# A change to a kernel

A Trainium2 kernel in raw Bass. Each change is traced through the code before it is run; then its result is given, and at the end why.

## The inputs

From the reference program:

~~~python
kernel_name = 'mk_xattn_ffn_d1_seqx_r4_aa7a8a'
~~~

The reference program's inputs, by name, type and shape:

~~~text
x: float32 [4, 512, 512]
ctx_2048: float32 [4, 512, 512]
L0_xattn_ln_w: float32 [512]
L0_xattn_ln_b: float32 [512]
L0_xattn_wq: float32 [2048, 512]
L0_xattn_wq_scale: float32 []
L0_xattn_q_in_scale: float32 [512]
L0_xattn_wqx: float32 [2048, 512]
L0_xattn_wqx_scale: float32 []
L0_xattn_qx_in_scale: float32 [512]
L0_xattn_wk: float32 [1024, 512]
L0_xattn_wk_scale: float32 []
L0_xattn_k_in_scale: float32 [512]
L0_xattn_wv: float32 [1024, 512]
L0_xattn_wv_scale: float32 []
L0_xattn_v_in_scale: float32 [512]
L0_xattn_w_kv_x: float32 [2048, 512]
L0_xattn_qln_w: float32 [128]
L0_xattn_qln_b: float32 [128]
L0_xattn_kln_w: float32 [128]
L0_xattn_kln_b: float32 [128]
L0_xattn_qxln_w: float32 [128]
L0_xattn_qxln_b: float32 [128]
L0_xattn_kxln_w: float32 [128]
L0_xattn_kxln_b: float32 [128]
L0_xattn_wproj: float32 [512, 4096]
L0_xattn_proj_w_scale: float32 []
L0_xattn_proj_in_scale: float32 []
L0_xattn_proj_smooth: float32 [4096]
L0_ffn_wq_gate: int32 [1408, 512]
L0_ffn_s_gate: float32 [1408]
L0_ffn_wq_up: int32 [1408, 512]
L0_ffn_s_up: float32 [1408]
L0_ffn_wq_down: int32 [512, 1408]
L0_ffn_s_down: float32 [512]
~~~

## The kernel

This version passes the check below. Parts that the changes do not touch are left out, as marked.

~~~python
from contextlib import ExitStack
import numpy as np
import concourse.bass as bass
from concourse import mybir
F32 = mybir.dt.float32
BF16 = mybir.dt.bfloat16
I16 = mybir.dt.int16
I32 = mybir.dt.int32
ALU = mybir.AluOpType
ACT = mybir.ActivationFunctionType
AX_X = mybir.AxisListType.X
P = 128
B, T, DM = 4, 512, 512
NTOK = B * T
G, D = 8, 128
HPG = 2
NH = G * HPG
CH = DM // P
TT = T // P
HID = 1408
HC = HID // P
SETS = 4
GW = 8 * D
STAGE_SIZE = 4 * DM
HEADS = 2 * HPG
UNITS = HEADS * TT
TILES = 2 * TT
EPS = 1e-5
# ... lines 29 to 31 left out
KEEP4 = 24.0
MAX_BINADE = 256.0
PP_BUFS = 4
# ... lines 35 to 44 stand in the diff
                  ("s_gate", HC), ("s_up", HC), ("proj_in", 1), ("proj_w", 1)):
    COLS[_name] = (sum(n for _, n in COLS.values()), _n)
NCOLS = sum(n for _, n in COLS.values())
# ... lines 48 to 54 stand in the diff
    with stack:
        def sb(name, shape, dt):
            return stack.enter_context(nc.sbuf_tensor(name, shape, dt))
        def psum(name):
            return stack.enter_context(nc.psum_tensor(name, [P, 512], F32))
        def sem(name):
            return stack.enter_context(nc.semaphore(name))
        wide = sb("wide", [P, 65536], BF16)
        local = sb("local", [P, 38720], BF16)
        v_hi = sb("v_hi", [P, 2, 2, TT, D + 2], BF16)
        rsmooth = sb("rsmooth", [P, 2 * HEADS * D], F32)
# ... lines 66 to 68 left out
        ident = sb("ident", [P, P], F32)
        col = sb("col", [P, NCOLS], F32)
        wscale = sb("wscale", [P, CH * 8], F32)
        qscaled = sb("qscaled", [P, 6], F32)
        pscale = sb("pscale", [P, 1], F32)
        centre = sb("centre", [P, 8], F32)
        minus_half = sb("minus_half", [P, TT], F32)
# ... lines 76 to 82 stand in the diff
        r_sum = sb("r_sum", [P, 4], F32)
        sq_sum = sb("sq_sum", [P, 2, 4], F32)
        head_rstd = sb("head_rstd", [P, 2, 4], F32)
        class Carve:
            def __init__(self, region):
                self.region, self.at = region, 0
            def __call__(self, shape, dt):
                n = int(np.prod(shape)) * (2 if dt in (F32, I32) else 1)
                v = self.region[:, self.at:self.at + n]
                self.at += n
                if dt != BF16:
                    v = v.bitcast(dt)
                if len(shape) == 1:
                    return v
                names = "abcde"[:len(shape)]
                return v.rearrange(f"p ({' '.join(names)}) -> p {' '.join(names)}",
                                   **{k: s for k, s in zip(names[1:], shape[1:])})
        def c_(name, i=0, n=1):
            at = COLS[name][0] + i
            return col[:, at:at + n]
        carve = Carve(wide)
        xq = carve([SETS, CH, NTOK], BF16)
        ctx_hi = carve([CH, NTOK], BF16)
        ctx_lo = carve([CH, NTOK], BF16)
        PART, PAR = CH * GW, 2 * CH * GW
        w_bf = carve([2 * PAR], BF16)
        carve = Carve(wide)
        heads_in = carve([G, HEADS, T], BF16)
        wgu = carve([CH, 2 * HID], BF16)
        wd = carve([HC, DM], BF16)
        x_res = carve([TT, DM], F32)
        carve.at = 2 * CH * NTOK + SETS * CH * NTOK + PAR - G * HEADS * DM
        wp = carve([G * HEADS, DM], BF16)
        stage = carve([2, STAGE_SIZE], F32)
        carve = Carve(stage.rearrange("p a b -> p (a b)").bitcast(BF16))
# ... lines 118 to 133 stand in the diff
        v_lo = carve([2, 2, TT, D], BF16)
        pp = carve([PP_BUFS, 2, T], BF16)
        p_exp = carve([2, T], F32)
        y = carve([2, T], BF16)
        carve.at += T
        summed = carve([T], BF16)
# ... lines 140 to 143 left out
        sq = carve([3, D + 2], F32)
        qk_full = carve([2, T], F32)
        carve = Carve(local)
        x1 = carve([2 * TT * DM], F32)
        z3 = carve([TT, DM], F32)
        y_out = carve([2, DM], F32)
        sdown = carve([DM], F32)
        h_hi = carve([HC, T], BF16)
        h_lo = carve([HC, T], BF16)
        zt_hi = carve([CH, T], BF16)
        zt_lo = carve([CH, T], BF16)
        ps_s = [psum(f"ps_s{i}") for i in range(2)]
        ps_pj = [psum(f"ps_pj{i}") for i in range(2)]
        ps_qt = psum("ps_qt")
# ... lines 158 to 163 stand in the diff
        def raw(c):
            return w_raw[:, bass.ds((c % 2) * GW, GW)]
        waited_act = sem("waited_act")
        waited_dve = sem("waited_dve")
        waited_sp = sem("waited_sp")
        smooth_in = sem("smooth_in")
        smooth_ready = sem("smooth_ready")
        cols_in = sem("cols_in")
        ident_zero = sem("ident_zero")
        ones_set = sem("ones_set")
        const_ready = sem("const_ready")
        scales_ready = sem("scales_ready")
        x_loaded = sem("x_loaded")
        ctx_loaded = sem("ctx_loaded")
        ctx_hi_done = sem("ctx_hi_done")
# ... lines 179 to 194 stand in the diff
        proj_done = sem("proj_done")
        sq_done = sem("sq_done")
# ... lines 197 to 218 left out
        heads_stored = sem("heads_stored")
# ... lines 220 to 239 left out
        out_stored = [sem(f"out_stored{i}") for i in range(2)]
# ... lines 241 to 252 left out
        QT_SLOTS = (10, 12, 14)
# ... lines 254 to 256 left out
        SUMS_LAG, SCALE_LAG, SCALE_PIECES, W_HI_LAG, W_LO_LAG = 2, 6, 2, 10, 11
# ... lines 258 to 267 left out
        EARLY_TILES, EARLY_FIRST = 3, SLOTS + 3
        EARLY_STEP = -(-EARLY_TILES * G * HEADS // (SLOTS + TAIL - EARLY_FIRST))
# ... lines 270 to 277 left out
        def tile_at(slot, lag, first, last):
            k, odd = divmod(slot - lag - 1, 2)
            n = GROUP_TILES - TILES if last else GROUP_TILES
            return [k] if not odd and k < n and (k >= 0 or not first) else []
        def turn_at(slot, lag, first, last):
            n = GROUP_TILES // TT - (2 if last else 0)
            at = [divmod(slot - lag - first_slot, 2 * TT) for first_slot in QT_SLOTS]
            return [(q, j) for j, (q, rest) in enumerate(at) if rest == 0 and q < n and (q >= 0 or not first)]
        def prep_at(slot, lag, last):
            return [c for c in range(CH) if PREP_FIRST + PREP_STEP * c + lag == slot and not last]
# ... lines 288 to 293 stand in the diff
        GROUP_TURNS = 3 * GROUP_TILES // TT
        def quad_place(q):
            return (q // 2 + 1) % 2, q % 2
        def smooth_rows_of(group_index, head):
            return rsmooth[:, bass.ds((group_index % 2) * (HEADS * D) + head * D, D)]
        def tile_bank(i, t):
            return START_BANKS[i % len(START_BANKS)] if at_start(t) else ps_pj[i % 2]
        def stage_pieces(wp_d, wg_d, wu_d, wd_d):
# ... lines 302 to 310 left out
            for r in range(0, HC, ROWS):
                rows = slice(r, min(r + ROWS, HC))
                pieces.append((v[:, rows], wd[:, rows], -128.0))
            return pieces
        def early_piece(n):
            r = EARLY_ROW + n * (GW // DM)
            rows = slice(r, r + GW // DM)
            return w_proj.rearrange("(f p) n -> p f n", p=P)[:, rows], wp[:, rows]
# ... lines 319 to 348 stand in the diff
                    sp.wait_ge(stage_done, n - 1)
                rows, width = src.shape[1], src.shape[2]
# ... lines 351 to 353 left out
            def group(g, first, last):
                for slot in slots(last):
                    for c in prep_at(slot, -PREP_FIRST, last):
                        sp.wait_ge(w_loaded, 16 * (CH * g + CH + c + FREE))
                        sp.wait_ge(w_ready, CH * g + CH + c - 1 + W_FREE)
                        src = wg_chunks[bass.ds(g + 1, 1), c].rearrange("o p n -> (o p) n")
                        sp.dma_start(raw(c), src).then_inc(w_loaded, 16)
                    if slot == SMOOTH_SLOT and not last:
                        sp.wait_ge(y_done, SLOTS * g + UNIT_FREE)
                        sp.dma_start(rsmooth[:, bass.ds(((g + 1) % 2) * (HEADS * D), HEADS * D)],
                                     smooth_rows[:, bass.ds((g + 1) * (HEADS * D), HEADS * D)]).then_inc(smooth_in, 16)
                    for u in unit_at(slot, TURN_LAG, first):
                        sp.wait_ge(plo_done, SLOTS * g + u + 1)
                        sp.sem_inc(waited_sp, 1)
                        if not first or u >= PT_BUFS:
                            sp.wait_ge(pv_done, SLOTS * g + u - PT_BUFS + 1)
                            sp.sem_inc(waited_sp, 1)
                        sp.dma_start_transpose(pt[:, u % PT_BUFS], pp[:, u % PP_BUFS].rearrange("p h t -> p (h t)"))\
                            .then_inc(pt_landed[u % PT_BUFS], 16)
                    for H in head_at(slot, HEAD_LAG, first):
                        sp.wait_ge(heads_done, GROUP_HEADS * g + H + 1)
                        sp.sem_inc(waited_sp, 1)
                        if H % HEADS == 0:
                            sp.wait_ge(heads_stored, 16 * B * g + 16 * (H // HEADS + FREE))
                            sp.sem_inc(waited_sp, 1)
                        sp.dma_start_transpose(heads_t[:, H % HEADS].rearrange("p (q s) -> p q s", s=P), heads_n[:, H % 2])\
                            .then_inc(turned[H % 2], 16)
                    for H in head_at(slot, STORE_LAG, first):
                        if H % HEADS == HEADS - 1:
# ... lines 383 to 385 left out
                            sp.dma_start(dst.rearrange("o p n -> (o p) n"), heads_t.rearrange("p h t -> p (h t)"))\
                                .then_inc(heads_stored, 16)
                    if last and slot in EARLY_SLOTS:
                        n = EARLY_SLOTS.index(slot)
                        if n == 0:
                            sp.wait_ge(w_ready, CH * G + W_FREE)
                        sp.wait_ge(w_loaded, 16 * (CH * G + n + FREE))
# ... lines 393 to 395 left out
                        sp.dma_start(raw(n).rearrange("p (r w) -> p r w", w=DM), src).then_inc(w_loaded, 16)
# ... lines 397 to 400 left out
                    if last and slot == HEADS_SLOT:
                        sp.wait_ge(heads_stored, 16 * (B * (G - 1) + 1 + FREE))
                        sp.dma_start(heads_in.rearrange("p g h t -> p g (h t)"),
                                     heads_dram[0].rearrange("g p n -> p g n")).then_inc(heads_back, 16)
                        sp.dma_start(x_res[:], x_tiles[0]).then_inc(x_back, 16)
# ... lines 406 to 411 left out
            sp.wait_ge(heads_done, B * HEADS * G)
            sp.dma_start(sdown[:], s_down).then_inc(sdown_in, 16)
            def store(b, tt):
                sp.wait_ge(out_ready, TT * b + tt + 1)
                dst = out_tiles[b, tt] if isinstance(b, int) else out_tiles[bass.ds(b, 1), tt].rearrange("o p d -> (o p) d")
                sp.dma_start(dst, y_out[:, tt % 2]).then_inc(out_stored[tt % 2], 16)
            sp.wait_ge(heads_stored, 16 * (B * G + FREE))
            with sp.Fori(1, B) as b:
                sp.wait_ge(pj_done, TT * b)
                sp.dma_start(heads_in.rearrange("p g h t -> p g (h t)"),
                             heads_dram[bass.ds(b, 1)].rearrange("o g p n -> p (o g) n")).then_inc(heads_back, 16)
                sp.wait_ge(x1_done, TT * b)
                sp.dma_start(x_res[:], x_tiles[bass.ds(b, 1)].rearrange("o p t d -> (o p) t d")).then_inc(x_back, 16)
# ... lines 425 to 428 left out
            for stored in out_stored:
                sp.wait_ge(stored, 16 * (B * TT // 2 + FREE))
        @block.tensor
# ... lines 432 to 444 stand in the diff
            def project(b, i, half, par, t):
                c0 = i % TT
                tok = slice(b * T + c0 * P, b * T + (c0 + 1) * P)
                dst = tile_bank(i, t)
                if half == 0 and at_start(t):
# ... lines 450 to 474 left out
            def turn_qk(q, j, n, tiles):
# ... lines 476 to 478 left out
                h = HEAD_OF_TURN[j]
                for i in range(TT):
# ... lines 481 to 500 stand in the diff
                        b, cross = u // UNITS, u // TT % HEADS // HPG
                        pe.wait_ge(pt_landed[u % PT_BUFS], 16 * SLOTS // PT_BUFS * g + 16 * (u // PT_BUFS + 1))
                        pe.wait_ge(y_done, SLOTS * g + u - 1 + UNIT_FREE)
                        acc = ps_o[u % 2][:, 0:D + 1]
                        for tc in range(TT):
                            vh, vl = v_hi[:, b % 2, cross, tc, 0:D + 1], v_lo[:, b % 2, cross, tc]
# ... lines 507 to 526 left out
                    if last and slot >= EARLY_FIRST:
# ... lines 528 to 533 left out
                        at = EARLY_STEP * (slot - EARLY_FIRST)
                        for n in range(at, min(at + EARLY_STEP, EARLY_TILES * G * HEADS)):
                            out_matmul(EARLY_BANKS[n // (G * HEADS)], n // (G * HEADS), n % (G * HEADS))
                    k, half = slot // 2, slot % 2
                    if k < (GROUP_TILES - TILES if last else GROUP_TILES):
# ... lines 539 to 544 stand in the diff
                group(g, False, False)
            group(G - 1, False, True)
            def out_projection(b):
                pe.wait_ge(clipped, b + 1)
                for tt in range(TT):
                    if tt >= 2:
                        pe.wait_ge(x1_done, TT * b + tt - 1)
# ... lines 552 to 558 stand in the diff
                    for c in range(CH):
                        last = tr(ps_zt[tt % 2][:, c * P:(c + 1) * P], z3[:, tt, c * P:(c + 1) * P], ident[:])
# ... lines 561 to 590 left out
            with pe.Fori(1, B) as b:
# ... lines 592 to 594 left out
                gate_up(b)
            down(B - 1, False)
# ... lines 597 to 628 stand in the diff
                a(sq[:, :, 0:D], tile_bank(i, t)[:, 0:3 * D].rearrange("p (h d) -> p h d", h=3), ACT.Square).then_inc(sq_done, 1)
            def v_part(b, i, t):
                a(v_hi[:, b % 2, i // TT, i % TT, 0:D], tile_bank(i, t)[:, 3 * D:4 * D], ACT.Copy).then_inc(vhi_done, 1)
            def head_norm(i, t, turns):
                act.wait_ge(vlo_done, t + 1)
                act.wait_ge(rstd_done, t + 1)
                if not isinstance(t, int) or t >= TILES:
# ... lines 636 to 645 left out
            def qk_high(q, j, n):
                act.wait_ge(qt_done, n + 1)
                b, cross = quad_place(q)
                w, bias = qk_columns(q, j)
                a(qk_hi[:, b, cross, HEAD_OF_TURN[j]], ps_qt[:], ACT.Identity, bias=bias, scale=w)
            def qk_whole(q, j, n):
                if not isinstance(n, int) or n >= 2:
                    act.wait_ge(qklo_done, n - 1)
                w, bias = qk_columns(q, j)
                a(qk_full[:, (q + j) % 2], ps_qt[:], ACT.Identity, bias=bias, scale=w).then_inc(full_done, 1)
# ... lines 656 to 683 stand in the diff
                rows, width = src.shape[1], src.shape[2]
                raw = stage[:, n % 2, 0:rows * width].bitcast(src.dtype).rearrange("p (r w) -> p r w", w=width)
                a(dst, raw, ACT.Copy, bias=offset).then_inc(stage_done, 1)
            def group(g, first, last):
                for slot in slots(last):
                    for k in tile_at(slot, SQ_LAG, first, last):
# ... lines 690 to 706 left out
                    if last and slot - CONVERT_LAG in EARLY_SLOTS:
                        n = EARLY_SLOTS.index(slot - CONVERT_LAG)
                        act.wait_ge(w_loaded, 16 * (CH * G + n + 1 + FREE))
                        src, dst = early_piece(n)
                        a(dst, raw(n).rearrange("p (r w) -> p r w", w=DM), ACT.Copy).then_inc(early_done, 1)
# ... lines 712 to 723 left out
            def finish(b):
# ... lines 725 to 728 left out
                def h_part(m):
                    act.wait_ge(hid_done, HC * b + m + 1)
                    a(h_hi[:, m], hid[:, m % 2], ACT.Copy).then_inc(hhi_done, 1)
                for m in range(HC):
# ... lines 733 to 735 left out
                    a(silu[:, m % 2], ps_pj[m % 2][:], ACT.Silu, scale=c_("s_gate", m)).then_inc(silu_done, 1)
# ... lines 737 to 739 left out
            with act.Fori(0, B) as b:
                finish(b)
        @block.gpsimd
        def _(pool):
            nc.gpsimd.memset(ident[:], 0.0).then_inc(ident_zero, 1)
            pool.wait_ge(ident_zero, 1)
            nc.gpsimd.affine_select(out=ident[:], in_=ident[:], compare_op=ALU.not_equal, fill=1.0, base=0,
# ... lines 747 to 793 stand in the diff
            def qk_rest(q, j, n):
                pool.wait_ge(full_done, n + 1)
                b, cross = quad_place(q)
                h = HEAD_OF_TURN[j]
                tt_(qk_lo[:, b, cross, h], qk_full[:, (q + j) % 2], qk_hi[:, b, cross, h], ALU.subtract)\
                    .then_inc(qklo_done, 1)
            for i in range(TILES):
# ... lines 801 to 806 left out
            def group(g, first, last):
                for slot in slots(last):
                    for q, j in turn_at(slot, REST_LAG, first, last):
                        qk_rest(q, j, GROUP_TURNS * g + 3 * (2 + q) + j)
                    for u in unit_at(slot, LO_LAG, first):
                        pool.wait_ge(exp_done, SLOTS * g + u + 1)
                        tt_(pp[:, u % PP_BUFS, 1], p_exp[:, u % 2], pp[:, u % PP_BUFS, 0], ALU.subtract)\
                            .then_inc(plo_done, 1)
                    for k in tile_at(slot, VAR_LAG, first, last):
                        head_power(tile_place(k)[1], GROUP_TILES * g + TILES + k)
            group(0, True, False)
            with pool.Fori(1, G - 1) as g:
# ... lines 819 to 825 stand in the diff
        @block.vector
# ... lines 827 to 843 stand in the diff
                v.tensor_scalar(qscaled[:, k:k + 1], c_(name), factor, None, ALU.mult)
# ... lines 845 to 850 stand in the diff
                sets = slice(s * CH, (s + 1) * CH)
                v.tensor_tensor(ln_scale[:, sets], c_("ln_w", 0, CH), rscale[:, sets], ALU.mult)
                v.tensor_tensor(ln_bias[:, sets], c_("ln_b", 0, CH), rscale[:, sets], ALU.mult)
            for k, s in ((0, 0), (1, 0), (2, 2), (3, 3), (4, 1), (5, 1)):
                last = v.tensor_scalar(wscale[:].rearrange("p (c k) -> p c k", k=8)[:, :, k], c_("in_scale", s * CH, CH),
                                       c_("w_scale", s), None, ALU.mult)
            last.then_inc(scales_ready, 1)
            dve.wait_ge(scales_ready, 1)
            def weight_sums(c, count):
                dve.wait_ge(w_loaded, 16 * (count + FREE))
                v.tensor_reduce(w_sum[:].rearrange("p (s k) -> p s k", s=2)[:, :, 0:3],
                                raw(c).rearrange("p (s k d) -> p s k d", s=2, k=4)[:, :, 0:3], AX_X, ALU.add).then_inc(w_step, 1)
                dve.wait_ge(w_step, 2 * count - 1)
                v.tensor_tensor(w_mean[:], w_sum[:], centre[:], ALU.mult).then_inc(w_step, 1)
            def weight_scale(c, piece, count):
                if piece == 0:
                    dve.wait_ge(w_step, 2 * count)
                n = 8 // SCALE_PIECES
                for k in range(n * piece, min(n * (piece + 1), 7)):
                    head = raw(c)[:, k * D:(k + 1) * D]
                    last = v.tensor_scalar(head, head, w_mean[:, k:k + 1], wscale[:, 8 * c + k:8 * c + k + 1],
                                           ALU.subtract, ALU.mult)
                if piece == SCALE_PIECES - 1:
                    last.then_inc(w_scaled, 1)
            def weight_lo(par, c, count):
                dve.wait_ge(w_hi_done, count)
                hi = w_bf[:, bass.ds(par * PAR + c * GW, GW)]
                lo = w_bf[:, bass.ds(par * PAR + c * GW + PART, GW)]
                v.tensor_tensor(lo, raw(c), hi, ALU.subtract).then_inc(w_ready, 1)
# ... lines 880 to 892 stand in the diff
                    last = v.tensor_scalar(dst[:, tt], src(tt), moments[:, tt, 0:1], rstd[:, tt:tt + 1],
                                           ALU.subtract, ALU.mult)
# ... lines 895 to 962 stand in the diff
                    .then_inc(red_done, 1)
            def v_rest(b, i, t):
# ... lines 965 to 980 stand in the diff
                                FP8_MAX, -FP8_MAX, ALU.min, ALU.max).then_inc(clipped, 1)
            def group(g, first, last):
                for slot in slots(last):
                    for u in unit_at(slot, Y_LAG, first):
                        dve.wait_ge(pv_done, SLOTS * g + u + 1)
                        v.reciprocal(r_sum[:, u % 4:u % 4 + 1], ps_o[u % 2][:, D:D + 1]).then_inc(rsum_done, 1)
# ... lines 987 to 990 left out
                    for u in unit_at(slot, Y_LAG, first):
                        H, qt = u // TT, u % TT
                        dve.wait_ge(rsum_done, SLOTS * g + u + 1)
                        if u % SLOTS == 0:
                            dve.wait_ge(smooth_ready, g + u // SLOTS + 1)
                        dve.sem_inc(waited_dve, 1)
# ... lines 997 to 1015 left out
                    for H in head_at(slot, QUANT_LAG, first):
# ... lines 1017 to 1020 left out
                        v.tensor_scalar(ps_y[:], ps_y[:, T // 2:T].bitcast(BF16), MIN_BINADE, MAX_BINADE, ALU.max, ALU.min).then_inc(mag_done, 1)
                        dve.wait_ge(mag_done, GROUP_HEADS * g + H + 1)
                        v.scalar_tensor_tensor(summed, ps_y[:], KEEP4, y[:, H % 2], ALU.mult, ALU.add).then_inc(total_done, 1)
                    if slot == RSMOOTH_SLOT and not last:
                        dve.wait_ge(smooth_in, 16 * (g + 2))
                        dve.sem_inc(waited_dve, 1)
                        rows = rsmooth[:, bass.ds(((g + 1) % 2) * (HEADS * D), HEADS * D)]
                        v.reciprocal(rows, rows).then_inc(smooth_ready, 1)
# ... lines 1029 to 1035 left out
            def x1_at(b, tt):
                if isinstance(b, int):
                    at = (b % 2) * TT * DM + tt * DM
                    return x1[:, at:at + DM]
                return x1[:, bass.ds((b % 2) * (TT * DM) + tt * DM, DM)]
            def residual(b, banks):
                dve.wait_ge(x_back, 16 * (b + 1))
                for tt in range(TT):
                    dve.wait_ge(pj_done, TT * b + tt + 1)
                    v.scalar_tensor_tensor(x1_at(b, tt), banks[tt][:], pscale[:, 0:1], x_res[:, tt], ALU.mult, ALU.add)\
# ... lines 1046 to 1052 stand in the diff
                    dve.wait_ge(down_done, TT * b + tt + 1)
                    v.tensor_tensor(scaled[:, tt % 2], ps_s[tt % 2][:], sdown[:], ALU.mult).then_inc(scaled_done, 1)
                    dve.wait_ge(scaled_done, TT * b + tt + 1)
                    dve.wait_ge(out_stored[tt % 2], 16 * (TT // 2 * b + tt // 2 + FREE))
                    v.tensor_tensor(y_out[:, tt % 2], scaled[:, tt % 2], x1_at(b, tt), ALU.add).then_inc(out_ready, 1)
            def hidden(b, clip_next):
                for tt in range(TT):
                    dve.wait_ge(zthi_done, TT * b + tt + 1)
                    dst = slice(tt * P, (tt + 1) * P)
                    v.tensor_tensor(zt_lo[:, :, dst], ps_zt[tt % 2].rearrange("p (c t) -> p c t", c=CH), zt_hi[:, :, dst],
                                    ALU.subtract).then_inc(ztlo_done, 1)
                for m in range(HC):
# ... lines 1065 to 1068 left out
                    v.scalar_tensor_tensor(hid[:, m % 2], ps_up[m % 2][:], c_("s_up", m), silu[:, m % 2],
                                           ALU.mult, ALU.mult).then_inc(hid_done, 1)
# ... lines 1071 to 1127 left out
~~~

## The check

Each version is built for the chip and then run in the instruction-level simulator with its race detector on. The run must end, and the outputs must be finite and agree with the reference within bounds. A version can fail by a data race, a semaphore race, a deadlock, NaN or inf, wrong values, a read of memory that it has not written, or a refusal by the build. The simulator fills memory that was never written with NaN and refuses most reads of bytes that still belong to an earlier tile.

## Change 1, to the kernel above

~~~diff
--- before.py
+++ after.py
@@ -35,10 +35,7 @@
 PT_BUFS = 4
 FREE = 1
 W_FREE = 2
-Y_FREE = 2
 QUANT_STEPS = 4
-QUANT_FREE = 2 * QUANT_STEPS
-Z_FREE = 2 * 2
 COLS = {}
 for _name, _n in (("ln_w", CH), ("ln_b", CH), ("in_scale", SETS * CH), ("w_scale", SETS), ("qln_w", 1), ("qln_b", 1),
                   ("qxln_w", 1), ("qxln_b", 1), ("kln_w", 1), ("kln_b", 1), ("kxln_w", 1), ("kxln_b", 1),
@@ -48,7 +45,7 @@
 def block_kernel(nc, x, ctx_t, w_group, w_proj, w_gate, w_up, w_down, cols, s_down, smooth_rows, out):
     x_tiles = x.rearrange("(b t p) d -> b p t d", b=B, p=P)
     out_tiles = out.rearrange("(b t p) d -> b t p d", b=B, p=P)
-    ctx_chunks = ctx_t.rearrange("(c p) t -> c p t", p=P)
+    ctx_chunks = ctx_t.rearrange("(c p) t -> p c t", p=P)
     wg_chunks = w_group.rearrange("g (c p) n -> g c p n", p=P)
     heads_dram = nc.dram_tensor("quantised_heads", (B, G, P, HEADS * T), BF16, kind="Internal").ap()
     stack = ExitStack()
@@ -76,7 +73,9 @@
         stats = sb("stats", [P, TT, 6], F32)
         moments = sb("moments", [P, TT, 2], F32)
         spread = sb("spread", [P, TT], F32)
+        neg_mean = sb("neg_mean", [P, TT], F32)
         rstd = sb("rstd", [P, TT], F32)
+        shift = sb("shift", [P, TT], F32)
         w_sum = sb("w_sum", [P, 8], F32)
         w_mean = sb("w_mean", [P, 8], F32)
         neg_max = sb("neg_max", [P, 4], F32)
@@ -118,16 +117,15 @@
         silu = carve([2, T], F32)
         hid = carve([2, T], F32)
         scaled = carve([2, DM], F32)
+        carve = Carve(wide)
+        carve.at = SETS * CH * NTOK + 2 * CH * NTOK + PAR
+        x_in = carve([2, TT, DM], F32)
         carve = Carve(local)
-        x_in = carve([2, TT, DM], F32)
+        carve.at = 2 * 2 * 2 * 3 * T + 2 * 2 * TT * D
         z2 = carve([TT, DM], F32)
-        carve.at += 2 * TT * 2 * D
-        y4 = carve([2, SETS * T], BF16)
-        mag4 = carve([2, SETS * T], BF16)
-        sum4 = carve([2, SETS * T], BF16)
-        z1 = carve([TT, DM], F32)
-        ctx_raw = carve([NTOK], F32)
-        rscale = mag4[:, 0, 0:2 * SETS * CH].bitcast(F32)
+        mag = carve([SETS * 2 * T], BF16)
+        ctx_raw = carve([CH, T], F32)
+        rscale = mag[:, 0:2 * SETS * CH].bitcast(F32)
         carve = Carve(local)
         qk_hi = carve([2, 2, 3, T], BF16)
         qk_lo = carve([2, 2, 3, T], BF16)
@@ -158,6 +156,7 @@
         ps_y = psum("ps_y")
         ps_o = [psum(f"ps_o{i}") for i in range(2)]
         ps_zt = [ps_qt, ps_y]
+        IN_BANKS = [*ps_o, ps_y]
         ps_up = ps_o
         EARLY_BANKS = [*ps_pj, ps_qt]
         START_BANKS = [*ps_pj, *ps_s]
@@ -179,16 +178,15 @@
         ctx_lo_done = sem("ctx_lo_done")
         ln_step = sem("ln_step")
         ln_var = sem("ln_var")
+        ln_pow = sem("ln_pow")
         ln_rstd = sem("ln_rstd")
         ln_z = sem("ln_z")
         zt_done = sem("zt_done")
-        y4_done = sem("y4_done")
+        in_scaled = sem("in_scaled")
         quant_step = sem("quant_step")
-        xq_even = sem("xq_even")
-        xq_odd = sem("xq_odd")
+        xq_done = sem("xq_done")
         w_loaded = sem("w_loaded")
         w_step = sem("w_step")
-        w_centred = sem("w_centred")
         w_scaled = sem("w_scaled")
         w_hi_done = sem("w_hi_done")
         w_ready = sem("w_ready")
@@ -288,6 +286,8 @@
         def tile_place(k):
             return (k // TILES + 1) % 2, k % TILES
         START_TURN = TT + 1
+        def pieces_until(b):
+            return CH + 2 * b
         def at_start(t):
             return isinstance(t, int) and t < TILES
         HEAD_OF_TURN = (2, 0, 1)
@@ -319,30 +319,32 @@
         block = stack.enter_context(nc.Block())
         @block.sync
         def _(sp):
-            for first in (x_loaded, w_loaded, heads_stored, *out_stored):
+            for first in (w_loaded, heads_stored, *out_stored):
                 sp.sem_inc(first, 16 * FREE)
             sp.dma_start(col[:], cols).then_inc(cols_in, 16)
-            sp.dma_start(rsmooth[:, 0:HEADS * D], smooth_rows[:, 0:HEADS * D]).then_inc(smooth_in, 16)
             def load_x(b):
-                sp.wait_ge(x_loaded, 16 * (b + FREE))
-                sp.wait_ge(ln_z, 2 * b - 3 + Z_FREE)
-                x_dst = local[:, bass.ds((b % 2) * (2 * TT * DM), 2 * TT * DM)].bitcast(F32)
-                sp.dma_start(x_dst.rearrange("p (t d) -> p t d", t=TT),
-                             x_tiles[bass.ds(b, 1)].rearrange("o p t d -> (o p) t d")).then_inc(x_loaded, 16)
+                if b >= 2:
+                    sp.wait_ge(ln_z, b - 1)
+                sp.dma_start(x_in[:, b % 2], x_tiles[b]).then_inc(x_loaded, 16)
             def load_weights(c):
-                sp.wait_ge(w_loaded, 16 * (c + FREE))
                 sp.wait_ge(w_ready, c - 1 + W_FREE)
-                sp.dma_start(raw(c), wg_chunks[0, bass.ds(c, 1)].rearrange("o p n -> (o p) n")).then_inc(w_loaded, 16)
-            def load_ctx(c):
-                sp.wait_ge(ctx_lo_done, c + FREE)
-                sp.dma_start(ctx_raw[:], ctx_chunks[bass.ds(c, 1)].rearrange("o p t -> (o p) t")).then_inc(ctx_loaded, 16)
+                sp.dma_start(raw(c), wg_chunks[0, c]).then_inc(w_loaded, 16)
+            def load_ctx(b):
+                if b >= 1:
+                    sp.wait_ge(ctx_lo_done, b)
+                sp.dma_start(ctx_raw[:], ctx_chunks[:, :, b * T:(b + 1) * T]).then_inc(ctx_loaded, 16)
             load_x(0)
             load_weights(0)
-            with sp.Fori(0, B - 1) as b:
-                load_x(b + 1)
-                load_weights(b + 1)
+            load_x(1)
+            load_weights(1)
+            load_ctx(0)
+            sp.dma_start(rsmooth[:, 0:HEADS * D], smooth_rows[:, 0:HEADS * D]).then_inc(smooth_in, 16)
+            load_x(2)
+            load_weights(2)
+            load_x(3)
+            load_weights(3)
+            for b in range(1, B):
                 load_ctx(b)
-            load_ctx(B - 1)
             def stage_load(n):
                 src, dst, _ = pieces[n]
                 if n >= 2:
@@ -432,13 +434,18 @@
         def _(pe):
             mm, tr = nc.tensor.matmul, nc.tensor.transpose
             pe.wait_ge(const_ready, 1)
-            with pe.Fori(0, B) as b:
-                pe.wait_ge(ln_z, 2 * b + 2 + Z_FREE)
+            def turn_in(b, c):
+                n = CH * b + c
+                if c == 0:
+                    pe.wait_ge(ln_z, b + 1)
+                if n >= len(IN_BANKS):
+                    pe.wait_ge(in_scaled, n + 1 - len(IN_BANKS))
+                for tt in range(TT):
+                    last = tr(IN_BANKS[n % len(IN_BANKS)][:, tt * P:(tt + 1) * P], z2[:, tt, c * P:(c + 1) * P], ident[:])
+                last.then_inc(zt_done, 1)
+            for b in range(B - 1):
                 for c in range(CH):
-                    pe.wait_ge(y4_done, CH * b + c - 1 + Y_FREE)
-                    for tt in range(TT):
-                        last = tr(ps_zt[c % 2][:, tt * P:(tt + 1) * P], z2[:, tt, c * P:(c + 1) * P], ident[:])
-                    last.then_inc(zt_done, 1)
+                    turn_in(b, c)
             def w_at(par, part, c, at, n):
                 start = part * PART + c * GW + at
                 return w_bf[:, bass.ds(par * PAR, PAR)][:, start:start + n]
@@ -481,20 +488,19 @@
                     last = tr(ps_qt[:, i * P:(i + 1) * P], qn[:, q % 2 * TT + i, h * D:(h + 1) * D], ident[:])
                 last.then_inc(qt_done, 1)
             pe.wait_ge(w_ready, CH + W_FREE)
-            pe.wait_ge(xq_even, CH // 2)
-            pe.wait_ge(xq_odd, CH // 2 + FREE)
+            pe.wait_ge(xq_done, pieces_until(0))
             for i in range(TILES):
                 if i == TT:
-                    pe.wait_ge(ctx_lo_done, CH + FREE)
+                    pe.wait_ge(ctx_lo_done, 1)
                 for half in range(2):
                     project(0, i, half, 0, i)
+                if i >= TT:
+                    turn_in(B - 1, i - TT)
                 if i == START_TURN:
                     for j in range(3):
                         turn_qk(0, j, j, TT)
             for j in range(3):
                 turn_qk(1, j, 3 + j, TILES)
-            pe.wait_ge(xq_even, B * CH // 2)
-            pe.wait_ge(xq_odd, B * CH // 2 + FREE)
             def group(g, first, last):
                 for slot in slots(last):
                     for u in unit_at(slot, PV_LAG, first):
@@ -539,6 +545,10 @@
                         b, i = k // TILES, k % TILES
                         if k == GROUP_TILES - TILES and half == 0:
                             pe.wait_ge(w_ready, CH * g + 2 * CH + W_FREE)
+                        if first and b + 1 < B and i == 0 and half == 0:
+                            pe.wait_ge(xq_done, pieces_until(b + 1))
+                        if first and b + 1 < B and i == TT and half == 1:
+                            pe.wait_ge(ctx_lo_done, b + 2)
                         project((b + 1) % B, i, half, (g + 1) % 2 if b == B - 1 else g % 2, GROUP_TILES * g + TILES + k)
             group(0, True, False)
             with pe.Fori(1, G - 1) as g:
@@ -552,7 +562,7 @@
                     for f in range(G * HEADS):
                         out_matmul(ps_s[tt % 2], tt, f)
             def turn_z(b):
-                pe.wait_ge(ln_z, 2 * B + b + 1 + Z_FREE)
+                pe.wait_ge(ln_z, B + b + 1)
                 for tt in range(TT):
                     if tt >= 2:
                         pe.wait_ge(ztlo_done, TT * b + tt - 1)
@@ -597,32 +607,46 @@
         @block.scalar
         def _(act):
             a = nc.scalar.activation
-            act.sem_inc(y4_done, Y_FREE)
             def weight_hi(par, c, count):
                 act.wait_ge(w_scaled, count)
                 act.sem_inc(waited_act, 1)
                 a(w_bf[:, bass.ds(par * PAR + c * GW, GW)], raw(c), ACT.Copy).then_inc(w_hi_done, 1)
             act.wait_ge(scales_ready, 1)
-            def scale_chunk(b, c):
-                act.wait_ge(zt_done, CH * b + c + 1)
-                act.wait_ge(quant_step, QUANT_STEPS * (CH * b + c - 1) + QUANT_FREE)
-                act.sem_inc(waited_act, 1)
+            def scale_in(b, c):
+                n = CH * b + c
+                act.wait_ge(zt_done, n + 1)
                 for s in range(SETS):
                     k = s * CH + c
-                    last = a(y4[:, c % 2, s * T:(s + 1) * T], ps_zt[c % 2][:], ACT.Identity,
+                    last = a(xq[:, s, c, b * T:(b + 1) * T], IN_BANKS[n % len(IN_BANKS)][:], ACT.Identity,
                              scale=ln_scale[:, k:k + 1], bias=ln_bias[:, k:k + 1])
-                last.then_inc(y4_done, 1)
+                last.then_inc(in_scaled, 1)
+            def normalise(b):
+                act.wait_ge(ln_rstd, b + 1)
+                act.wait_ge(zt_done, CH * b)
+                for tt in range(TT):
+                    last = a(z2[:, tt], x_in[:, b % 2, tt], ACT.Identity, scale=rstd[:, tt:tt + 1], bias=shift[:, tt:tt + 1])
+                last.then_inc(ln_z, 1)
             def ctx_part(b):
                 act.wait_ge(ctx_loaded, 16 * (b + 1))
-                act.sem_inc(waited_act, 1)
-                a(ctx_hi[:, bass.ds(b, 1)].rearrange("p o t -> p (o t)"), ctx_raw[:], ACT.Copy).then_inc(ctx_hi_done, 1)
-            with act.Fori(0, B - 1) as b:
-                scale_chunk(b, 0)
-                weight_hi(0, b, b + 1)
-                scale_chunk(b, 1)
-                ctx_part(b)
-                scale_chunk(b, 2)
-                scale_chunk(b, 3)
+                a(ctx_hi[:, :, b * T:(b + 1) * T], ctx_raw[:], ACT.Copy).then_inc(ctx_hi_done, 1)
+            scale_in(0, 0)
+            scale_in(0, 1)
+            weight_hi(0, 0, 1)
+            scale_in(0, 2)
+            weight_hi(0, 1, 2)
+            scale_in(0, 3)
+            normalise(1)
+            ctx_part(0)
+            scale_in(1, 0)
+            weight_hi(0, 2, 3)
+            scale_in(1, 1)
+            weight_hi(0, 3, 4)
+            scale_in(1, 2)
+            scale_in(1, 3)
+            for b in (2, 3):
+                normalise(b)
+                for c in range(CH if b == 2 else 0):
+                    scale_in(b, c)
             def squares(i, t):
                 act.wait_ge(proj_done, t + 1)
                 act.wait_ge(red_done, t)
@@ -656,28 +680,26 @@
             def qk_part(q, j, n):
                 qk_high(q, j, n)
                 qk_whole(q, j, n)
-            scale_chunk(B - 1, 0)
-            weight_hi(0, B - 1, B)
-            scale_chunk(B - 1, 1)
-            ctx_part(B - 1)
-            scale_chunk(B - 1, 2)
-            act.wait_ge(zt_done, B * CH)
-            squares(0, 0)
-            v_part(0, 0, 0)
-            scale_chunk(B - 1, 3)
             for i in range(TILES):
+                if i > TT:
+                    scale_in(B - 1, i - TT - 1)
+                squares(i, i)
+                v_part(0, i, i)
                 if i >= 1:
-                    squares(i, i)
-                    v_part(0, i, i)
                     head_norm(i - 1, i - 1, 0)
+                if i == 2:
+                    ctx_part(1)
                 if i == START_TURN:
                     for j in range(3):
                         qk_part(-2, j, j)
+                    ctx_part(2)
+            scale_in(B - 1, CH - 1)
             head_norm(TILES - 1, TILES - 1, 0)
             for j in range(3):
                 qk_part(-1, j, 3 + j)
-            act.wait_ge(xq_odd, B * CH // 2 + FREE)
-            act.wait_ge(xq_even, B * CH // 2)
+            ctx_part(3)
+            act.wait_ge(xq_done, pieces_until(B - 1))
+            act.wait_ge(ctx_lo_done, B)
             def convert(n):
                 src, dst, offset = stage_pieces(w_proj, w_gate, w_up, w_down)[n]
                 act.wait_ge(stage_loaded[n % 2], 16 * (n // 2 + 1))
@@ -747,47 +769,17 @@
                                     pattern=[[-1, P]], channel_multiplier=1).then_inc(const_ready, 1)
             nc.gpsimd.memset(minus_half[:], -0.5).then_inc(const_ready, 1)
             tt_ = nc.gpsimd.tensor_tensor
-            def spread_cols(v):
-                return v.unsqueeze(2).to_broadcast([P, 8, D])
-            def by_head(c):
-                return raw(c).rearrange("p (k d) -> p k d", k=8)
-            def weight_centre(c, count):
-                pool.wait_ge(w_step, 2 * count)
-                tt_(by_head(c), by_head(c), spread_cols(w_mean[:]), ALU.subtract).then_inc(w_centred, 1)
-            def weight_scale(c, count):
-                pool.wait_ge(w_centred, count)
-                tt_(by_head(c), by_head(c), spread_cols(wscale[:, bass.ds(8 * c, 8)]), ALU.mult).then_inc(w_scaled, 1)
             def power(n):
                 pool.wait_ge(ln_var, n + 1)
-                tt_(rstd[:], spread[:], minus_half[:, 0:TT], ALU.pow).then_inc(ln_rstd, 1)
+                return tt_(rstd[:], spread[:], minus_half[:, 0:TT], ALU.pow)
             pool.wait_ge(const_ready, 2)
-            pool.wait_ge(scales_ready, 1)
-            def odd_chunk(b, c):
-                pool.wait_ge(quant_step, QUANT_STEPS * (CH * b + c + 1) + QUANT_FREE)
-                tt_(xq[:, :, c, bass.ds(b * T, T)], sum4[:, 1].rearrange("p (s t) -> p s t", t=T),
-                    mag4[:, 1].rearrange("p (s t) -> p s t", t=T), ALU.subtract).then_inc(xq_odd, 1)
-            pool.sem_inc(xq_odd, FREE)
-            def prepare_weights(b):
-                weight_centre(b, b + 1)
-                weight_scale(b, b + 1)
-            def rests(b):
-                pool.wait_ge(w_hi_done, b + 1)
-                tt_(w_bf[:, bass.ds(b * GW + PART, GW)], raw(b), w_bf[:, bass.ds(b * GW, GW)], ALU.subtract)\
-                    .then_inc(w_ready, 1)
-                pool.wait_ge(ctx_hi_done, b + 1)
-                tt_(ctx_lo[:, bass.ds(b, 1)].rearrange("p o t -> p (o t)"), ctx_raw[:],
-                    ctx_hi[:, bass.ds(b, 1)].rearrange("p o t -> p (o t)"), ALU.subtract).then_inc(ctx_lo_done, 1)
-            power(0)
-            power(1)
-            prepare_weights(0)
-            with pool.Fori(0, B - 1) as b:
-                power(2 * b + 2)
-                rests(b)
-                odd_chunk(b, 1)
-                power(2 * b + 3)
-                prepare_weights(b + 1)
-                odd_chunk(b, 3)
-            rests(B - 1)
+            power(0).then_inc(ln_rstd, 1)
+            for b in range(1, B):
+                if b >= 2:
+                    pool.wait_ge(ln_z, b)
+                power(b).then_inc(ln_pow, 1)
+                pool.wait_ge(ln_pow, b)
+                tt_(shift[:], neg_mean[:], rstd[:], ALU.mult).then_inc(ln_rstd, 1)
             def head_power(i, t):
                 pool.wait_ge(red_done, t + 1)
                 tt_(head_rstd[:, i % 2, 0:3], sq_sum[:, i % 2, 0:3], minus_half[:, 0:3], ALU.pow).then_inc(rstd_done, 1)
@@ -819,7 +811,7 @@
                 group(g, False, False)
             group(G - 1, False, True)
             with pool.Fori(0, B) as b:
-                power(2 * B + b)
+                power(B + b).then_inc(ln_rstd, 1)
                 for m in range(HC):
                     pool.wait_ge(hhi_done, HC * b + m + 1)
                     tt_(h_lo[:, m], hid[:, m % 2], h_hi[:, m], ALU.subtract).then_inc(hlo_done, 1)
@@ -827,17 +819,12 @@
         def _(dve):
             v = nc.vector
             dve.sem_inc(w_ready, W_FREE)
-            dve.sem_inc(ln_z, Z_FREE)
-            dve.sem_inc(quant_step, QUANT_FREE)
-            dve.sem_inc(ctx_lo_done, FREE)
             dve.sem_inc(y_done, UNIT_FREE)
             v.memset(v_hi[:, :, :, :, D:D + 2].rearrange("p a b c n -> p (a b c) n"), 1.0)
             v.memset(centre[:], 1.0 / D).then_inc(ones_set, 1)
             dve.wait_ge(ones_set, 1)
             dve.wait_ge(cols_in, 16)
             v.reciprocal(rscale, c_("in_scale", 0, SETS * CH)).then_inc(ones_set, 1)
-            dve.wait_ge(smooth_in, 16)
-            v.reciprocal(rsmooth[:, 0:HEADS * D], rsmooth[:, 0:HEADS * D]).then_inc(smooth_ready, 1)
             v.tensor_tensor(pscale[:], c_("proj_in"), c_("proj_w"), ALU.mult)
             for k, (name, factor) in enumerate((("qln_w", 1.0), ("qln_b", D ** -0.5), ("qxln_w", 1.0), ("qxln_b", D ** -0.5),
                                                 ("kln_w", D ** 0.5), ("kxln_w", D ** 0.5))):
@@ -845,6 +832,7 @@
             v.memset(w_sum[:], 0.0)
             v.memset(centre[:, 3:4], 0.0)
             v.memset(centre[:, 7:8], 0.0)
+            v.memset(sq[:, :, D:D + 2], D * EPS)
             v.memset(wscale[:], 1.0).then_inc(ones_set, 1)
             dve.wait_ge(ones_set, 3)
             for s in range(SETS):
@@ -880,13 +868,19 @@
             def ln_stats(src):
                 for tt in range(TT):
                     v.bn_stats(stats[:, tt], src(tt)).then_inc(ln_step, 1)
-            def ln_variance(n):
+            def ln_moments(n):
                 dve.wait_ge(ln_step, LN_STEPS * n + TT)
                 dve.sem_inc(waited_dve, 1)
                 for tt in range(TT):
                     v.bn_aggr(moments[:, tt], stats[:, tt]).then_inc(ln_step, 1)
                 dve.wait_ge(ln_step, LN_STEPS * (n + 1))
+            def ln_variance(n):
                 v.tensor_scalar(spread[:], moments[:, :, 1], EPS, None, ALU.add).then_inc(ln_var, 1)
+            def ln_twice_variance(n):
+                if n >= 1:
+                    dve.wait_ge(ln_rstd, n)
+                v.tensor_scalar(neg_mean[:], moments[:, :, 0], -1.0, None, ALU.mult)
+                v.tensor_scalar(spread[:], moments[:, :, 1], 1.0 + EPS, EPS * EPS, ALU.mult, ALU.add).then_inc(ln_var, 1)
             def ln_apply(n, src, dst):
                 dve.wait_ge(ln_rstd, n + 1)
                 for tt in range(TT):
@@ -895,68 +889,36 @@
                 last.then_inc(ln_z, 1)
             def layer_norm(n, src, dst):
                 ln_stats(src)
+                ln_moments(n)
                 ln_variance(n)
                 ln_apply(n, src, dst)
-            def clip(n, val):
+            def quantise(n, b, c, wide_by, between=None):
+                val = xq[:, :, c:c + wide_by, b * T:(b + 1) * T]
+                magnitude = mag[:, 0:SETS * wide_by * T].rearrange("p (s c t) -> p s c t", s=SETS, c=wide_by)
+                dve.wait_ge(in_scaled, CH * b + c + wide_by)
                 v.tensor_scalar(val, val, FP8_MAX, -FP8_MAX, ALU.min, ALU.max).then_inc(quant_step, 1)
-            def binade(n, val, magnitude):
-                dve.wait_ge(quant_step, QUANT_STEPS * n + QUANT_FREE + 1)
+                dve.wait_ge(quant_step, QUANT_STEPS * n + 1)
                 v.tensor_scalar(magnitude.bitcast(I16), val.bitcast(I16), EXPONENT, None, ALU.bitwise_and)\
                     .then_inc(quant_step, 1)
-            def grain(n, magnitude):
-                dve.wait_ge(quant_step, QUANT_STEPS * n + QUANT_FREE + 2)
+                dve.wait_ge(quant_step, QUANT_STEPS * n + 2)
                 v.tensor_scalar(magnitude, magnitude, MIN_BINADE, KEEP4, ALU.max, ALU.mult).then_inc(quant_step, 1)
-            def round_up(n, val, magnitude, total):
-                dve.wait_ge(quant_step, QUANT_STEPS * n + QUANT_FREE + 3)
-                v.tensor_tensor(total, val, magnitude, ALU.add).then_inc(quant_step, 1)
-            def quantise(n, val, magnitude, total, free):
-                clip(n, val)
-                dve.wait_ge(quant_step, QUANT_STEPS * n + QUANT_FREE + 1)
-                free()
-                binade(n, val, magnitude)
-                grain(n, magnitude)
-                round_up(n, val, magnitude, total)
+                if between is not None:
+                    evacuate(between)
+                dve.wait_ge(quant_step, QUANT_STEPS * n + 3)
+                v.tensor_tensor(val, val, magnitude, ALU.add).then_inc(quant_step, 1)
+                dve.wait_ge(quant_step, QUANT_STEPS * (n + 1))
+                v.tensor_tensor(val, val, magnitude, ALU.subtract).then_inc(xq_done, 1)
             def x_at(b):
-                xb = local[:, bass.ds((b % 2) * (2 * TT * DM), 2 * TT * DM)].bitcast(F32)
-                return lambda tt: xb[:, tt * DM:(tt + 1) * DM]
-            def z1_at(tt):
-                return z1[:, tt]
-            def quantise_chunk(b, c, own=False):
-                n = CH * b + c
-                dve.wait_ge(y4_done, n + 1 + Y_FREE)
-                def free():
-                    if c % 2:
-                        dve.wait_ge(xq_odd, CH // 2 * b + c // 2 + FREE)
-                quantise(n, y4[:, c % 2], mag4[:, c % 2], sum4[:, c % 2], free)
-                if own or c % 2 == 0:
-                    dve.wait_ge(quant_step, QUANT_STEPS * (n + 1) + QUANT_FREE)
-                    v.tensor_tensor(xq[:, :, c, bass.ds(b * T, T)], sum4[:, c % 2].rearrange("p (s t) -> p s t", t=T),
-                                    mag4[:, c % 2].rearrange("p (s t) -> p s t", t=T), ALU.subtract)\
-                        .then_inc(xq_odd if c % 2 else xq_even, 1)
-            dve.wait_ge(x_loaded, 16 * (1 + FREE))
-            layer_norm(0, x_at(0), z1)
-            dve.wait_ge(ln_z, 1 + Z_FREE)
-            layer_norm(1, z1_at, z2)
-            weight_sums(0, 1)
-            with dve.Fori(0, B - 1) as b:
-                n = 2 * b + 2
-                dve.wait_ge(x_loaded, 16 * (b + 2 + FREE))
-                dve.sem_inc(waited_dve, 1)
-                ln_stats(x_at(b + 1))
-                quantise_chunk(b, 0)
-                ln_variance(n)
-                quantise_chunk(b, 1)
-                ln_apply(n, x_at(b + 1), z1)
-                dve.wait_ge(ln_z, n + 1 + Z_FREE)
-                dve.sem_inc(waited_dve, 1)
-                ln_stats(z1_at)
-                quantise_chunk(b, 2)
-                ln_variance(n + 1)
-                dve.wait_ge(w_centred, b + 1)
-                weight_sums(b + 1, b + 2)
-                dve.wait_ge(zt_done, CH * (b + 1))
-                ln_apply(n + 1, z1_at, z2)
-                quantise_chunk(b, 3)
+                return lambda tt: x_in[:, b % 2, tt]
+            def start_norm(b):
+                dve.wait_ge(x_loaded, 16 * (b + 1))
+                ln_stats(x_at(b))
+                ln_moments(b)
+                ln_twice_variance(b)
+            def ctx_rest(b):
+                dve.wait_ge(ctx_hi_done, b + 1)
+                at = slice(b * T, (b + 1) * T)
+                v.tensor_tensor(ctx_lo[:, :, at], ctx_raw[:], ctx_hi[:, :, at], ALU.subtract).then_inc(ctx_lo_done, 1)
             def head_squares(i, t):
                 dve.wait_ge(sq_done, t + 1)
                 v.tensor_reduce(sq_sum[:, i % 2, 0:3], sq[:, :, 0:D + 1], AX_X, ALU.add)\
@@ -965,16 +927,49 @@
                 dve.wait_ge(vhi_done, t + 1)
                 v.tensor_tensor(v_lo[:, b % 2, i // TT, i % TT], tile_bank(i, t)[:, 3 * D:4 * D],
                                 v_hi[:, b % 2, i // TT, i % TT, 0:D], ALU.subtract).then_inc(vlo_done, 1)
-            v.memset(sq[:, :, D:D + 2], D * EPS).then_inc(ones_set, 1)
-            quantise_chunk(B - 1, 0, True)
-            quantise_chunk(B - 1, 1, True)
-            dve.wait_ge(ctx_lo_done, CH + FREE)
-            dve.wait_ge(ones_set, 4)
-            for i in range(TILES):
+            def evacuate(i):
                 head_squares(i, i)
                 v_rest(0, i, i)
-                if i < 2:
-                    quantise_chunk(B - 1, 2 + i, True)
+            def weights_centred(c):
+                weight_sums(c, c + 1)
+                for piece in range(SCALE_PIECES):
+                    weight_scale(c, piece, c + 1)
+            start_norm(0)
+            weight_sums(0, 1)
+            ln_apply(0, x_at(0), z2)
+            for piece in range(SCALE_PIECES):
+                weight_scale(0, piece, 1)
+            weights_centred(1)
+            quantise(0, 0, 0, 1)
+            start_norm(1)
+            weight_lo(0, 0, 1)
+            quantise(1, 0, 1, 1)
+            weight_lo(0, 1, 2)
+            quantise(2, 0, 2, 1)
+            weights_centred(2)
+            quantise(3, 0, 3, 1)
+            weights_centred(3)
+            weight_lo(0, 2, 3)
+            weight_lo(0, 3, 4)
+            ctx_rest(0)
+            start_norm(2)
+            quantise(4, 1, 0, 2)
+            start_norm(3)
+            evacuate(0)
+            evacuate(1)
+            quantise(5, 1, 2, 2, 2)
+            evacuate(3)
+            ctx_rest(1)
+            quantise(6, 2, 0, 2, 4)
+            evacuate(5)
+            quantise(7, 2, 2, 2, 6)
+            evacuate(7)
+            ctx_rest(2)
+            quantise(8, 3, 0, 2)
+            quantise(9, 3, 2, 2)
+            ctx_rest(3)
+            dve.wait_ge(smooth_in, 16)
+            v.reciprocal(rsmooth[:, 0:HEADS * D], rsmooth[:, 0:HEADS * D]).then_inc(smooth_ready, 1)
             def clip_heads(b):
                 dve.wait_ge(heads_back, 16 * (b + 1))
                 v.tensor_scalar(heads_in.rearrange("p g h t -> p (g h t)"), heads_in.rearrange("p g h t -> p (g h t)"),
@@ -1046,7 +1041,7 @@
                         .then_inc(x1_done, 1)
                 dve.wait_ge(x1_done, TT * (b + 1))
                 dve.sem_inc(waited_dve, 1)
-                layer_norm(2 * B + b, lambda tt: x1_at(b, tt), z3)
+                layer_norm(B + b, lambda tt: x1_at(b, tt), z3)
             def output(b):
                 dve.wait_ge(sdown_in, 16)
                 for tt in range(TT):
~~~

### Trace

1. Hunks in order.
- Constants: `Y_FREE`, `QUANT_FREE`, `Z_FREE` go.
- `ctx_chunks` becomes p-c-t. `neg_mean` and `shift` are added.
- Carving: `x_in` moves into `wide`; `z2`, `mag`, `ctx_raw` sit in `local`. `y4`, `mag4`, `sum4`, `z1` go.
- `IN_BANKS` is `[*ps_o, ps_y]`.
- Semaphores: `ln_pow`, `in_scaled`, `xq_done` come; `y4_done`, `xq_even`, `xq_odd`, `w_centred` go. `pieces_until` is added.
- Sync: `x_loaded` loses its FREE seed; `load_x` and `load_weights` lose their waits on `x_loaded` and `w_loaded`; `load_ctx` loads one batch; the loop is unrolled.
- Tensor: `turn_in`, with waits on `xq_done` and `ctx_lo_done` inside the first group.
- Scalar: `scale_in` writes `xq` directly; `normalise`; new order.
- Pool: the weight work, `rests` and `odd_chunk` leave; `power` remains and the `shift` product is added.
- Vector: a folded double norm, in-place `quantise`, `weights_centred`, `evacuate`, a new order. Late norms count from B instead of 2B.

2. Space. CH*NTOK = 4*2048 = 8192. `x_in` starts at 49152 + PAR 8192 = 57344 and takes 2*4*512*2 = 8192 elements, ending at 65536, the exact end of `wide`. It covers the second parity of `w_bf`, while the start uses parity 0 only. In `local`, `z2` starts at 12288+2048 = 14336, `mag` at 18432, `ctx_raw` at 22528, ending at 26624 of 38720. `qk_hi`, `qk_lo` and `v_lo` fill exactly 0 to 14336, so they do not meet `z2`. `pp` does overlap `z2`, but it belongs to the attention units later. What shares 22528 to 26624 in the carving that holds `pp` is in left-out lines 140 to 143, so that overlap stays undecided.

3. Is the folded norm right? For variance v the second norm has variance v/(v+e). The product of the two scales is 1/sqrt(v+ev+e²), which is `spread` = v(1+EPS)+EPS*EPS raised to -0.5. `shift` = -mean*rstd, and `normalise` computes rstd*x+shift. This agrees with the two norms it replaces.

4. Are `spread`, `rstd`, `neg_mean` and `shift` overwritten early? `ln_twice_variance(n)` waits `ln_rstd >= n` before writing `neg_mean` and `spread`. Pool's trip b=2 waits `ln_z >= 2`, which `normalise(1)` raises after reading `rstd` and `shift`. At b=1, `power` waits `ln_var >= 2`; that comes from `start_norm(1)`, issued behind `ln_apply(0)` and a chain of completion waits on its successors. `tt_(shift...)` waits `ln_pow >= b`, which covers the same-engine read. These close.

5. Deadlock over the new orders? Vector: `ln_apply(0)` gives `ln_z` 1. Tensor turns chunks 0 to 2; chunk 3 waits `in_scaled >= 1`. Scalar does `scale_in(0,0)`, `scale_in(0,1)`, then `weight_hi(0,0,1)` on `w_scaled` 1, produced before `quantise(0)`. `weights_centred(2)` needs the third weight DMA, which waits `w_ready >= 3`; the seed is 2 and `weight_lo(0,0,1)` adds one earlier. Before it, `load_x(2)` waits `ln_z >= 1`. `load_x(3)` waits `ln_z >= 2` from `normalise(1)`, which follows `scale_in(0,3)` and needs nothing of weight 3. `weight_lo(0,2,3)` needs `w_hi_done` 3, after `ctx_part(0)`. No cycle appears here.

6. Piece counts. Batch 0 has four `quantise` calls, later batches two each. `pieces_until` gives 4, 6, 8, 10, and the last call is number 9, raising `xq_done` to 10. `quant_step` rises by four per call (clip, binade, grain, add), and the closing subtract raises `xq_done` instead. The waits 4n+1, 4n+2, 4n+3, 4(n+1) match.

7. Are DMA completions still told apart? On Sync the first lines now run:
`sp.dma_start(x_in[:, b % 2], x_tiles[b]).then_inc(x_loaded, 16)`, guarded only by `if b >= 2: sp.wait_ge(ln_z, b - 1)`.
For b=0 and b=1 there is no wait. Between them comes `load_weights(0)`, whose `sp.wait_ge(w_ready, c - 1 + W_FREE)` is `w_ready >= 1`, met by Vector's seed of 2. So `load_x(0)` and `load_x(1)` can both be in flight, both raising `x_loaded`. The consumer is `dve.wait_ge(x_loaded, 16 * (b + 1))`, that is 16 for b=0. Does anything on Vector's side order the second DMA behind that wait? Nothing printed does: Sync depends on neither `ln_step` nor `x_loaded` between them.

8. Could issue order on one queue save it? The Trainium skill's page on DMA says that completion is not FIFO per issuing engine, and that two DMAs in flight sharing one semaphore let the second one's early engine completions fill the count, so that a chunk is read stale. With 16 increments of +1 from each DMA, the value 16 can be, for instance, 15 of `load_x(0)` and one of `load_x(1)`. `bn_stats` would then read an `x_in[:, 0]` that has not fully landed. The removed `sp.wait_ge(x_loaded, 16 * (b + FREE))` had held each load until the previous one was complete.

9. The same fault on weights. `load_weights(0)` waits for 1 and `load_weights(1)` for 2, both met by the seed. Both raise `w_loaded`, while `weight_sums(0, 1)` waits `16 * (1 + FREE)` = 32, seed 16 included. Two increments can meet that wait too. The unchanged group code still has `sp.wait_ge(w_loaded, 16 * (CH * g + CH + c + FREE))` before its DMA, which keeps a single load in flight; the new start lacks it.

10. Remaining DMA semaphores. `load_ctx(b)` waits `ctx_lo_done >= b`, and that subtract followed `ctx_loaded` through `ctx_hi_done`, so one is in flight at a time. For x, loads 2 and 3 can also overlap the tail of an earlier one: `load_x(2)` needs `ln_z` 1, which says only that x 0 was consumed, not that x 1 landed.

11. Weighing. Arithmetic, space and progress hold as far as printed. The shared `x_loaded` count is met first, at Vector's first wait for x, and `w_loaded` follows in the same way. The increments are unordered whatever the schedule, so a detector of semaphore races should report it before any value is compared. The forecast is a semaphore race at the `x_loaded` wait.

Verdict before the run: it fails with a semaphore race (chance of passing: 8 in 100).

### Result

The version failed with a semaphore race.

~~~text
SemaphoreRace: DVE (I-13448) waits for semaphore $110 x_loaded >= 16, which can be met by SP (I-57) (incremented it to 16) and also by SP (I-60) (incremented it to 32): on hardware the wait may pass after either.
~~~

## Trying a fix

Steps 7 and 8 found this fault: Vector's wait `x_loaded >= 16` can count increments of SP's I-57 or I-60, the loads for b=0 and b=1. Each load must wait for its predecessor's full count. Steps 9 and 10 show the same slip on `w_loaded` and later x loads.

~~~diff
--- before.py
+++ after.py
@@ -324,8 +324,11 @@
             sp.dma_start(col[:], cols).then_inc(cols_in, 16)
             def load_x(b):
+                if b >= 1:
+                    sp.wait_ge(x_loaded, 16 * b)
                 if b >= 2:
                     sp.wait_ge(ln_z, b - 1)
                 sp.dma_start(x_in[:, b % 2], x_tiles[b]).then_inc(x_loaded, 16)
             def load_weights(c):
+                sp.wait_ge(w_loaded, 16 * (c + FREE))
                 sp.wait_ge(w_ready, c - 1 + W_FREE)
                 sp.dma_start(raw(c), wg_chunks[0, c]).then_inc(w_loaded, 16)
~~~

Load b of x now starts only after 16*b, and weight load c after 16*(c+1), seed included, so each increment follows those that earlier waits count. The new waits need only DMAs already issued and should close no cycle. Risks remain: the left-out carving may overlap `ctx_raw`, and the later first wait on `smooth_in` may meet the group's second load, depending on `SMOOTH_SLOT`. Passing is still likely. Chance of passing: 84 in 100.

The patched version passed the check.

The run confirms that the patched version passes, though not on a chip, and tested neither the `x_loaded` wait nor the `w_loaded` wait alone. The counts are cured, with more order than needed: loads 0 and 1 of x fill different halves, as weight loads 0 and 1 do, and their overlap is given up. "Each load must wait for its predecessor's full count" is false: an `x_loaded` semaphore per half would do. The forecast's risks about `ctx_raw` and `SMOOTH_SLOT` were guesses at left-out lines.

## Why change 1 failed

The rule is the message's, and step 8's page of the Trainium skill gives the chip's reason: each engine posts its own increment. Before the change, `sp.wait_ge(x_loaded, 16 * (b + FREE))` and `sp.wait_ge(w_loaded, 16 * (c + FREE))` kept one load in flight per semaphore. A chip could be harmed: that page reports stale partitions from shared semaphores. This kernel's chip behaviour is not run.

The trace in hindsight. Step 7 decided it, with step 8 giving the rule. Step 9's second fault is real by the same rule, though the message does not name it and a version with that fault alone is not run; the patched version closes it with the `w_loaded` wait. Step 10's overlap is real too: `load_x(2)` follows Vector's wait for x 0 but not its wait for 32. Step 2 left the overlap at 22528 to 26624 open on left-out lines; the patched version leaves the carving alone, and the check accepts it. The check likewise accepts the arithmetic and progress of steps 3 to 6.

To carry over. When a change removes the issuer's wait on its own DMA semaphore, check each consumer wait on that semaphore: a DMA that the wait does not count must raise it only after that wait, or after the increments that the wait counts. A free destination buffer does not by itself separate their counts.
